# A change to a kernel

A Trainium2 kernel in raw Bass. Each change is traced through the code before it is run; then its result is given, and at the end why.

## The inputs

From the reference program:

~~~python
kernel_name = 'mk_adaln_ffn_d1_seqx_r4_c95fc1'
~~~

The reference program's inputs, by name, type and shape:

~~~text
x: float32 [32, 64, 1024]
itok_B_8_3872: int32 [32]
L0_cond_log_dt: float32 [64]
L0_cond_C: float32 [64, 64, 2]
L0_cond_log_A_real: float32 [64, 64]
L0_cond_A_imag: float32 [64, 64]
L0_cond_D: float32 [64]
L0_ffn_gate_qweight: int32 [128, 2752]
L0_ffn_gate_scales: float16 [8, 2752]
L0_ffn_gate_zeros: int32 [8, 344]
L0_ffn_up_qweight: int32 [128, 2752]
L0_ffn_up_scales: float16 [8, 2752]
L0_ffn_up_zeros: int32 [8, 344]
L0_ffn_down_qweight: int32 [344, 1024]
L0_ffn_down_scales: float16 [22, 1024]
L0_ffn_down_zeros: int32 [22, 128]
~~~

## The kernel

This version passes the check below. Parts that the changes do not touch are left out, as marked.

~~~python
from contextlib import ExitStack
import numpy as np
import concourse.bass as bass
from concourse import mybir
F32 = mybir.dt.float32
F32R = mybir.dt.float32r
F16 = mybir.dt.float16
BF16 = mybir.dt.bfloat16
I32 = mybir.dt.int32
U16 = mybir.dt.uint16
ALU = mybir.AluOpType
ACT = mybir.ActivationFunctionType
P = 128
B, H, L = 32, 64, 1024
NS = 64
HID, INTER, PACK, GROUP = 1024, 2752, 8, 128
KT = L // P
# ... lines 18 to 30 stand in the diff
TAIL = NT - 1
M_TAIL = INTER - TAIL * P
TILES = 2 * NT
NH = HID // P
ROWS = G * NT
LAG = 11
QRING = 4
# ... lines 38 to 40 left out
TWO_PI = 2 * np.pi
PI1 = 6.28125
PI2 = float(np.float32(int((TWO_PI - PI1) * 2 ** 21) / 2 ** 21))
PI3 = float(np.float32(TWO_PI - PI1 - PI2))
LN2 = float(np.log(2))
LN2_1 = 0.693359375
LN2_2 = float(np.float32(LN2 - LN2_1))
PI_BELOW = float(np.nextafter(np.float32(np.pi), np.float32(0)))
C_B, C_A, C_LCOL = 0, 32, 64
C_OFFR, C_OFFR_T, C_OFFL, C_OFFL_T, C_NHPI = 72, 73, 74, 75, 76
# ... lines 51 to 59 stand in the diff
    t[:, C_OFFL] = np.where(real, np.pi / 2, np.pi)
    t[:, C_OFFL_T] = np.where(real, 0.25, 0.5)
# ... lines 62 to 68 stand in the diff
    def inc(self, ins):
        ins.then_inc(self.sem, 1)
        self.n += 1
    def value(self):
        return self.n
def is_tail(tau):
    return tau % NT == TAIL
# ... lines 76 to 79 left out
def down_at(tau, hid):
    n = NH * tau + hid
    return n + turns_before(n)
# ... lines 83 to 86 left out
def load_at(m, tau):
    if m in ("g", "u"):
        return "gu".index(m) if tau == 0 else 2 * tau + full_before(tau) - 1 + "gu".index(m)
    ahead = 0 if tau + 1 == TILES else 1 if is_tail(tau + 1) else 2
    return 2 * tau + full_before(tau + 1) + 1 + ahead
# ... lines 92 to 97 stand in the diff
            return ctx.enter_context(nc.sbuf_tensor(name, shape, dt))
        def sem(name):
            return ctx.enter_context(nc.semaphore(name))
        pair = [ctx.enter_context(nc.psum_tensor(f"pair{i}", [P, 2, 512], F32)) for i in range(4)]
        bank = [pair[i // 2][:, i % 2, :] for i in range(8)]
# ... lines 103 to 116 stand in the diff
            k_sb = sbo("k_sb", [32, HC, 32])
            par = sbo("par", [P, 4, H])
            zero = sbo("zero", [H, P])
            ident = sbo("ident", [P, P])
            with ExitStack() as early:
                def sbe(name, shape, dt=F32):
                    return early.enter_context(nc.sbuf_tensor(name, shape, dt))
                logs = sbe("logs", [H, 1 + NS])
                exps = sbe("exps", [H, 1 + NS])
                power = sbe("power", [H, 1 + NS])
                power_i = sbe("power_i", [H, 1 + NS], I32)
                rest = sbe("rest", [H, 1 + NS])
                c_in = sbe("c_in", [H, NS, 2])
                ai_in = sbe("ai_in", [H, NS])
                dt, eA = exps[:, 0:1], exps[:, 1:1 + NS]
                (are, are_arg, aim, exp_are, half_aim, arg_s, arg_c, sn, cs, em1, t1, t2, t3, zr, zi, inv) = (
                    sbe(n, [H, NS]) for n in ("are", "are_arg", "aim", "exp_are", "half_aim", "arg_s", "arg_c", "sn",
                                              "cs", "em1", "t1", "t2", "t3", "zr", "zi", "inv"))
            y_nat = sbo("y_nat", [P, 2, KT, P])
            tab = sbo("tab", [P, C_N])
# ... lines 137 to 143 stand in the diff
            s_rows = sbo("s_rows", [P, 3, 2, P], F16)
            s_full = sbo("s_full", [P, 3, 2, P])
            s_none = sbo("s_none", [P, 2, 2, P])
            s_inv = s_none[:].rearrange("p m a n -> p (m a n)")[:, 0:2 * ROWS].rearrange("p (m r) -> p m r", m=2)
            z_rows = sbo("z_rows", [P, 3, 2, P // PACK], I32)
            z_one = sbo("z_one", [P, 3, 2, P], BF16)
        with ExitStack() as half_2:
            y2 = half_2.enter_context(nc.sbuf_tensor("y2", [P, KT, HALF], F32))
        o16 = sb("o16", [P, NH, HALF], F16)
        x_fin = sb("x_fin", [P, 4, HID])
        acc = sb("acc", [P, NH, HALF])
        sil = sb("sil", [P, 2, 512])
        mid_h = sb("mid_h", [P, 2, HALF], F32R)
        mid_l = sb("mid_l", [P, 2, HALF], F32R)
        w = {m: [None, sb(f"w{m}1", [P, G, P], F32R)] for m in ("g", "u")}
        w["d"] = [sb("wd0", [P, HID], F32R), None]
        q_in = [sb(f"q_in{i}", [P, G, P], I32) for i in range(2)]
        w["g"][0], w["u"][0] = sb("wg0", [P, G, P], F32R), sb("wu0", [P, G, P], F32R)
        z_in = [sb(f"z_in{i}", [P, G, P], BF16) for i in range(2)]
        q_in += [sb(f"q_in{i}", [P, G, P], I32) for i in range(2, QRING)]
        z_in += [sb(f"z_in{i}", [P, G, P], BF16) for i in range(2, QRING)]
        w["d"][1] = sb("wd1", [P, HID], F32R)
        ai_loaded, c_loaded, d_loaded = sem("ai_loaded"), sem("c_loaded"), sem("d_loaded")
        tab_in, ident_in_sb, lens_in = sem("tab_in"), sem("ident_in_sb"), sem("lens_in")
        x_loaded = [sem(f"x_loaded{i}") for i in range(NG)]
        logs_in, u_all_ready = sem("logs_in"), sem("u_all_ready")
        t_loaded = [sem(f"t_loaded{i}") for i in range(TRING)]
        k_stored, zero_stored, const_ready = sem("k_stored"), sem("zero_stored"), sem("const_ready")
        dve_step = sem("dve_step")
# ... lines 173 to 185 stand in the diff
        q_loaded = [sem(f"q_loaded{i}") for i in range(QRING)]
        q_shifted, centered = sem("q_shifted"), sem("centered")
        gate_mm, gate_scaled, up_mm, up_scaled = sem("gate_mm"), sem("gate_scaled"), sem("up_mm"), sem("up_scaled")
        mid_done, midh_done, midl_done = sem("mid_done"), sem("midh_done"), sem("midl_done")
        down_mm, down_taken = sem("down_mm"), sem("down_taken")
        x2_cast, x2_split = sem("x2_cast"), sem("x2_split")
        o16_done = [sem("o16_done0"), sem("o16_done1")]
        x_fin_in = [sem(f"x_fin_in{i}") for i in range(8)]
        out_ready, out_stored = sem("out_ready"), [sem(f"out_stored{i}") for i in range(4)]
        gate_ps, down_ps, up_ps = pair[0], [pair[1], pair[2]], pair[3]
        def x_rows(g):
            return bass.AP(x.tensor, g * (HG * L), [[H * L, B], [L, HG], [1, L]])
        def x_in(g):
            return u_all[:, g].rearrange("p c r -> p (c r)")
        def x_slot(hf, tt):
            if hf == 1 and tt >= 4:
                return q_in[tt - 4][:].rearrange("p g n -> p (g n)").bitcast(F32)
# ... lines 203 to 205 left out
        def _(sp):
            sp.dma_start(logs[:, 0:1], log_dt.rearrange("(h o) -> h o", o=1)).then_inc(logs_in, 16)
            sp.dma_start(logs[:, 1:1 + NS], log_A).then_inc(logs_in, 16)
            sp.dma_start(ai_in[:], A_imag).then_inc(ai_loaded, 16)
            sp.dma_start(tab[:], ctab).then_inc(tab_in, 16)
            sp.dma_start(x_in(0), x_rows(0)).then_inc(x_loaded[0], 16)
            sp.dma_start(ident[:], ident_in).then_inc(ident_in_sb, 16)
# ... lines 213 to 219 stand in the diff
            sp.wait_ge(zero_stored, 16)
# ... lines 221 to 227 stand in the diff
                for hh in range(HG):
# ... lines 229 to 235 stand in the diff
                for m, s in ((0, gs), (1, us)):
                    sp.dma_start(s_rows[:, m, 0, :],
                                 bass.AP(s.tensor, 0, [[P, 16], [INTER, G], [1, P]])).then_inc(rows_in, 16)
                    sp.dma_start(s_rows[0:5 * G, m, 1, :],
                                 bass.AP(s.tensor, 16 * P, [[P, 5], [INTER, G], [1, P]])).then_inc(rows_in, 16)
                    sp.dma_start(s_rows[5 * G:6 * G, 0, 1, M_TAIL * m:M_TAIL * m + M_TAIL],
                                 bass.AP(s.tensor, TAIL * P, [[INTER, G], [1, M_TAIL]])).then_inc(rows_in, 16)
                sp.dma_start(s_rows[:, 2, 0, :], bass.AP(ds.tensor, 0, [[P, P], [1, P]])).then_inc(rows_in, 16)
                sp.dma_start(s_rows[0:ROWS - P, 2, 1, :],
                             bass.AP(ds.tensor, P * P, [[P, ROWS - P], [1, P]])).then_inc(rows_in, 16)
                zw, row = P // PACK, INTER // PACK
                for m, z in ((0, gz), (1, uz)):
                    sp.dma_start(z_rows[:, m, 0, :],
                                 bass.AP(z.tensor, 0, [[zw, 16], [row, G], [1, zw]])).then_inc(rows_in, 16)
                    sp.dma_start(z_rows[0:5 * G, m, 1, :],
                                 bass.AP(z.tensor, 16 * zw, [[zw, 5], [row, G], [1, zw]])).then_inc(rows_in, 16)
                    sp.dma_start(z_rows[5 * G:6 * G, 0, 1, zw // 2 * m:zw // 2 * m + zw // 2],
                                 bass.AP(z.tensor, TAIL * zw, [[row, G], [1, zw // 2]])).then_inc(rows_in, 16)
                sp.dma_start(z_rows[:, 2, 0, :], bass.AP(dz.tensor, 0, [[zw, P], [1, zw]])).then_inc(rows_in, 16)
                sp.dma_start(z_rows[0:ROWS - P, 2, 1, :],
                             bass.AP(dz.tensor, P * zw, [[zw, ROWS - P], [1, zw]])).then_inc(rows_in, 16)
            sp.dma_start(shifts[:], stab).then_inc(shifts_in, 16)
# ... lines 258 to 314 stand in the diff
                if tau + 1 < TILES:
                    load_weights("g", tau + 1)
                    if not is_tail(tau + 1):
                        load_weights("u", tau + 1)
                load_weights("d", tau)
                if tau == NT + 1:
                    sp.wait_ge(x2_split, KT)
# ... lines 322 to 337 left out
            sp.wait_ge(centered, loads)
# ... lines 339 to 343 left out
                else:
                    sp.wait_ge(down_taken, turn_at(1, tt // 2) + 1)
                store_out(1, tt)
            for tt in range(4):
# ... lines 348 to 358 stand in the diff
                pool.tensor_tensor(xs[:, 1, :, here], y_nat[:, g % 2], xs[:, 0, :, here].bitcast(F32), ALU.subtract
                                   ).then_inc(x1_split, 1)
            def split_mid(tau):
                n = M_TAIL if is_tail(tau) else P
                pool.wait_ge(mid_done, tau + 1)
                if tau >= 2:
                    pool.wait_ge(down_mm, down_at(tau - 2, NH - 1) + 1)
# ... lines 366 to 373 stand in the diff
                                   ).then_inc(x2_split, 1)
            def cast_out(hid):
                pool.wait_ge(x2_split, KT)
                pool.wait_ge(down_taken, down_at(TAIL, hid) + 1)
                pool.tensor_copy(o16[:, hid, :], acc[:, hid, :]).then_inc(o16_done[0], 1)
            for tau in range(TILES):
                if tau == TAIL:
# ... lines 381 to 383 left out
                if tau == TAIL:
# ... lines 385 to 392 left out
        def _(act):
            act.wait_ge(ident_in_sb, 16)
            act.copy(ident16[:], ident[:]).then_inc(ident16_ready, 1)
# ... lines 396 to 403 left out
            def functions_right(c):
                n = CHUNKS[c][1]
                act.wait_ge(f_args, c * 5 + 4)
                act.activation(e_r[:, 0:n], e_r[:, 0:n], ACT.Exp).then_inc(f_done, 1)
                act.wait_ge(f_args, c * 5 + 5)
                act.activation(e_l[:, 0:n], e_l[:, 0:n], ACT.Exp).then_inc(f_done, 1)
                act.wait_ge(f_args, c * 5 + 6)
                act.activation(s_r[:, 0:n], s_r[:, 0:n], ACT.Sin).then_inc(f_done, 1)
            def functions_left(c):
                n = CHUNKS[c][1]
                act.wait_ge(f_args, c * 5 + 7)
# ... lines 415 to 457 stand in the diff
                        functions_right(c)
                    if c < NCH and g % 4 == 1:
                        functions_left(c)
                    if g < HALF_G:
                        act.wait_ge(y_ready, 2 * g + 2)
                        act.copy(xs[:, 0, :, P * g:P * g + P], y_nat[:, g % 2]).then_inc(x1_cast, 1)
            def scale_gate(tau, g):
                hf, t = divmod(tau, NT)
                for tb in range(2):
                    act.wait_ge(gate_mm, 2 * (G * tau + g) + tb + 1)
                    act.activation(gate_ps[:, tb, :], gate_ps[:, tb, :], ACT.Copy,
                                   scale=ratio[:, 0, G * t + g:G * t + g + 1]).then_inc(gate_scaled, 1)
            def take_gate(tau):
                hf, t = divmod(tau, NT)
                if tau:
                    act.wait_ge(midl_done, tau)
                n, to = (M_TAIL, P - M_TAIL) if t == TAIL else (P, 0)
                for tb in range(2):
                    act.wait_ge(gate_mm, 2 * (G * tau + G - 1) + tb + 1)
                    act.activation(sil[to:to + n, tb, :], gate_ps[0:n, tb, :], ACT.Silu,
                                   scale=ratio[0:n, 0, G * t + G - 1:G * t + G]).then_inc(gate_scaled, 1)
            def scale_up(tau, g):
                hf, t = divmod(tau, NT)
                for tb in range(2):
                    act.wait_ge(up_mm, 2 * (G * full_before(tau) + g) + tb + 1)
                    act.activation(up_ps[:, tb, :], up_ps[:, tb, :], ACT.Copy,
                                   scale=ratio[:, 1, G * t + g:G * t + g + 1]).then_inc(up_scaled, 1)
            for tau in range(TILES):
                for g in range(G):
# ... lines 487 to 490 left out
                    if tau == TAIL:
                        act.copy(xs[:, 0, g, :], y2[:, g, :]).then_inc(x2_cast, 1)
                    if g < G - 1 and not is_tail(tau):
                        scale_up(tau, g)
            for hid in range(NH):
                act.wait_ge(down_taken, down_at(TILES - 1, hid) + 1)
                act.copy(o16[:, hid, :], acc[:, hid, :]).then_inc(o16_done[1], 1)
        @block.vector
        def _(dve):
# ... lines 500 to 575 left out
            def wide(v, c):
                h0, n = CHUNKS[c]
# ... lines 578 to 580 left out
            def arguments(c):
                n = CHUNKS[c][1]
                if c:
                    dve.wait_ge(lr_ready, c)
                    dve.wait_ge(k_mm, c)
                dve.tensor_tensor(e_r[:, 0:n], wide(0, c), exponents(C_B, c), ALU.mult).then_inc(f_args, 1)
                dve.tensor_tensor(e_l[:, 0:n], wide(0, c), exponents(C_A, c), ALU.mult).then_inc(f_args, 1)
                dve.tensor_tensor(th_r[:, 0:n], wide(1, c), exponents(C_B, c), ALU.mult)
                do(dve.tensor_tensor(th_l[:, 0:n], wide(1, c), exponents(C_A, c), ALU.mult))
# ... lines 590 to 596 left out
            def reduce_right(c):
                n = CHUNKS[c][1]
                reduce(s_r[:, 0:n], th_r[:, 0:n], turns[:, 0:n], C_OFFR, C_OFFR_T)
                dve.tensor_scalar(s_r[:, 0:n], s_r[:, 0:n], -PI_BELOW, None, ALU.max).then_inc(f_args, 1)
            def reduce_left(c):
                n = CHUNKS[c][1]
                a, b = p_1[:, 0:n], p_2[:, 0:n]
                reduce(a, th_l[:, 0:n], turns[:, 0:n], C_OFFL, C_OFFL_T)
                do(dve.tensor_scalar(a, a, -PI_BELOW, None, ALU.max))
                do(dve.scalar_tensor_tensor(out=b, in0=a, scalar=-1.0, in1=a, op0=ALU.mult, op1=ALU.max))
                dve.sem_inc(f_args, 2)
            def combine(c):
                n = CHUNKS[c][1]
                a, b = p_1[:, 0:n], p_2[:, 0:n]
                dve.wait_ge(f_done, c * 5 + 8)
                dve.tensor_tensor(right[:, 0:n], e_r[:, 0:n], s_r[:, 0:n], ALU.mult)
                do(dve.tensor_tensor(a, a, wide(2, c), ALU.mult))
                do(dve.tensor_tensor(b, b, wide(3, c), ALU.mult))
                do(dve.tensor_tensor(a, a, b, ALU.subtract))
                dve.tensor_tensor(left[:, 0:n], a, e_l[:, 0:n], ALU.mult).then_inc(lr_ready, 1)
            def take_kernel(c):
                h0, n = CHUNKS[c]
                dve.wait_ge(k_mm, c + 1)
# ... lines 620 to 627 stand in the diff
                for k in range(2):
                    here = 0 if g < HALF_G else P * (g - HALF_G)
                    rows = y_nat[:, g % 2] if g < HALF_G else y2[:]
                    dve.wait_ge(conv_mm, g * HG + 2 * k + 2)
                    dve.tensor_tensor(
                        rows[:, :, here:here + P].rearrange("p c (b h) -> p h c b", h=HG)[:, 2 * k:2 * k + 2],
                        conv_ps[g % 2][k].rearrange("p (h c b) -> p h c b", h=2, c=KT),
                        bass.AP(mask_t[:].tensor, 0, [[KT * B, P], [0, 2], [B, KT], [1, B]]),
                        ALU.mult).then_inc(y_ready, 1)
            def unpack_rows():
                dve.wait_ge(rows_in, 16 * 16)
                words = z_rows[:].bitcast(U16).rearrange("p m a w -> p (m a w)")
                raw = z_one[:].bitcast(U16).rearrange("p m a n -> p (m a n)")
                for a in range(4):
                    ins = dve.tensor_scalar(raw.rearrange("p (w a) -> p w a", a=4)[:, :, a], words, 4 * a, 15,
                                            ALU.logical_shift_right, ALU.bitwise_and)
                do(ins)
                dve.tensor_scalar(z_one[:].rearrange("p m a n -> p (m a n)"), raw, 1.0, None, ALU.add
                                  ).then_inc(z_ready, 1)
                do(dve.tensor_scalar(s_none[:], s_rows[:, 0:2], 0.0, TINY, ALU.is_equal, ALU.mult))
                dve.tensor_copy(s_full[:, 2], s_rows[:, 2]).then_inc(s_ready, 1)
                dve.tensor_tensor(s_full[:, 0:2], s_rows[:, 0:2], s_none[:], ALU.add).then_inc(s_ready, 1)
            def take_scales():
                dve.wait_ge(s_turned, 1)
                do(dve.tensor_copy(s_turn[:, 0:2], s_ps[0].rearrange("p (m r) -> p m r", m=2)[:, :, 0:ROWS]))
                do(dve.tensor_copy(s_turn[:, 2], s_ps[1][:, 0:ROWS]))
                do(dve.reciprocal(s_inv, s_turn[:, 0:2]))
                by_group = [v.rearrange("p m (t g) -> p (m t) g", g=G) for v in (ratio[:], s_turn[:, 0:2], s_inv)]
                do(dve.tensor_tensor(by_group[0][:, :, 0:G - 1], by_group[1][:, :, 0:G - 1], by_group[2][:, :, 1:G],
                                     ALU.mult),
# ... lines 658 to 680 stand in the diff
                    dve.wait_ge(up_mm, 2 * G * full_before(tau - 1))
# ... lines 682 to 689 stand in the diff
            def multiply(tau):
                hf, t = divmod(tau, NT)
                dve.wait_ge(gate_scaled, 2 * G * (tau + 1))
                if t == TAIL:
                    n0 = P - M_TAIL
                    dve.scalar_tensor_tensor(out=sil[0:M_TAIL], in0=gate_ps[n0:P],
# ... lines 696 to 701 left out
            def take_down(tau, hid):
                hf, t = divmod(tau, NT)
                at = down_at(tau, hid)
                ps = down_ps[at % 2][:].rearrange("p a b -> p (a b)")
                scale = s_down[:, NH * t + hid:NH * t + hid + 1]
                dve.wait_ge(down_mm, at + 1)
                if t == 0:
                    if hf == 1:
                        dve.wait_ge(o16_done[0], hid + 1)
                    dve.tensor_scalar(acc[:, hid, :], ps, scale, None, ALU.mult).then_inc(down_taken, 1)
                else:
                    dve.wait_ge(down_taken, down_at(tau - 1, hid) + 1)
                    dve.scalar_tensor_tensor(out=acc[:, hid, :], in0=ps, scalar=scale, in1=acc[:, hid, :],
                                             op0=ALU.mult, op1=ALU.add).then_inc(down_taken, 1)
            def finish(hf, j):
                at = turn_at(hf, j)
                dve.wait_ge(down_mm, at + 1)
                for i in range(2):
                    tt = 2 * j + i
                    dve.wait_ge(x_fin_in[tt if hf else tt % 4], 48 if hf and tt < 4 else 16 if hf else 16 * (tt // 4 + 1))
                    to = x_slot(hf, tt)
                    dve.tensor_tensor(to, down_ps[at % 2][:, i, :].bitcast(F16), to, ALU.add
                                      ).then_inc(out_ready if i == 0 else down_taken, 1)
            dve.wait_ge(tab_in, 16)
            arguments(0)
            reduce_right(0)
            reduce_left(0)
            combine(0)
            dve.wait_ge(lens_in, 16)
            do(dve.tensor_copy(lens[:], lens_i[:]))
# ... lines 732 to 767 stand in the diff
                        multiply(tau - 1)
                    n = G * tau + g - LAG
                    if n >= 0:
# ... lines 771 to 773 left out
                    if tau + 1 < TILES:
                        if g == 1:
                            shift("g", tau + 1)
# ... lines 777 to 783 left out
                    if g == 5:
                        shift("d", tau)
                    if g == 6:
                        center("d", tau)
# ... lines 788 to 790 left out
            for j in range(4):
                finish(1, j)
        @block.tensor
# ... lines 794 to 814 stand in the diff
                if c:
                    pe.wait_ge(k_sb_ready, c)
                for h in range(CHUNKS[c][1]):
                    mm = pe.matmul(k_ps[0:32, 32 * h:32 * h + 32], left[:, h, :], right[:, h, :],
                                   start=True, stop=True)
                mm.then_inc(k_mm, 1)
# ... lines 821 to 840 stand in the diff
            def turn_scales():
                pe.wait_ge(s_ready, 2)
                for m in range(3):
                    to = s_ps[m // 2][:, 256 * (m % 2):256 * (m % 2) + ROWS]
                    pe.transpose(to[:, 0:P], s_full[:, m, 0, :], ident[:])
# ... lines 846 to 861 stand in the diff
                if g == 0:
                    pe.wait_ge(centered, load_at("g", tau) + 1)
                    if tau == 0:
                        pe.wait_ge(x1_split, HALF_G)
                    if tau and is_tail(tau - 1):
# ... lines 867 to 869 left out
                for tb in range(2):
                    if G * tau + g:
                        pe.wait_ge(gate_scaled, 2 * (G * tau + g) - 1 + tb)
                    for part in range(2):
                        mm = pe.matmul(gate_ps[:, tb, :], w["g"][tau % 2][:, g, :],
                                       xs[:, part, g, 512 * tb:512 * tb + 512],
                                       start=g == 0 and part == 0, stop=part == 1, skip_group_check=g > 0)
                    mm.then_inc(gate_mm, 1)
            def up(tau, g):
# ... lines 879 to 882 left out
                for tb in range(2):
                    if g:
                        pe.wait_ge(up_scaled, 2 * ((G - 1) * full_before(tau) + g) - 1 + tb)
                    for part in range(2):
                        mm = pe.matmul(up_ps[:, tb, :], w["u"][tau % 2][:, g, :],
                                       xs[:, part, g, 512 * tb:512 * tb + 512],
# ... lines 889 to 904 stand in the diff
                if j == 0:
                    pe.wait_ge(o16_done[hf], NH)
                    pe.wait_ge(ident16_ready, 1)
                pe.wait_ge(down_taken, at - 1)
                for i in range(2):
                    to = down_ps[at % 2][:, i, :].bitcast(F16)
                    for hid in range(NH):
                        mm = pe.transpose(to[:, P * hid:P * hid + P],
                                          o16[:, hid, P * (2 * j + i):P * (2 * j + i) + P], ident16[:])
                mm.then_inc(down_mm, 1)
            pe.wait_ge(y_ready, 2 * NG)
# ... lines 916 to 940 left out
        args.append(nc.dram_tensor(name, a.shape, mybir.dt.from_np(a.dtype), kind="ExternalInput").ap())
# ... lines 942 to 950 left out
~~~

## The check

Each version is built for the chip and then run in the instruction-level simulator with its race detector on. The run must end, and the outputs must be finite and agree with the reference within bounds. A version can fail by a data race, a semaphore race, a deadlock, NaN or inf, wrong values, a read of memory that it has not written, or a refusal by the build. The simulator fills memory that was never written with NaN and refuses most reads of bytes that still belong to an earlier tile. The race detector takes semaphore waits and drains, with what follows from them, as order. Queue order serves between TensorE's matmuls and transposes, except in the row-tile case below; on another engine it does not order a compute instruction's write after an earlier compute instruction's read, whatever the distance. It also counts as data races, when nothing orders them, two engines on one PSUM bank and 32-partition quadrant, reads included; two matmuls from different row tiles of one tiling mode into one bank and quadrant; and two Pool instructions in which different Q7 cores both read or both write the same 16 partitions, the cores being counted from each operand's start partition. A wait on an engine's compute instruction covers its earlier compute instructions. Most reads of SBUF or PSUM bytes last written under another tensor's name are refused, padding included.

## Change 1, to the kernel above

~~~diff
--- before.py
+++ after.py
@@ -18,13 +18,13 @@
 HG = 4
 NG = H // HG
 HC = 16
-CHUNKS = ((0, 4), (4, 4), (8, 8), (16, 16), (32, 16), (48, 16))
+CHUNKS = ((0, 8), (8, 8), (16, 16), (32, 16), (48, 16))
 NCH = len(CHUNKS)
-AHEAD = 3
+AHEAD = 2
 TOK = B * H
 HALF = TOK // 2
 HALF_G = NG // 2
-KPAD = P + L
+KPAD = L + P
 TRING = 8
 G = 8
 NT = 22
@@ -51,9 +51,9 @@
 C_N = 80
 def const_table():
     t = np.zeros((P, C_N), np.float32)
-    t[:, C_B:C_B + 32] = np.arange(32)
-    t[:, C_A:C_A + 32] = 32 * np.arange(32)
-    t[:, C_LCOL:C_LCOL + KT] = P * np.arange(KT)[None, :] + np.arange(P)[:, None]
+    t[:, C_B:C_B + 32] = np.arange(32)[::-1]
+    t[:, C_A:C_A + 32] = 32 * np.arange(32)[::-1]
+    t[:, C_LCOL:C_LCOL + KT] = P * np.arange(KT)[None, :] + np.arange(P)[::-1, None]
     real = np.arange(P) < NS
     t[:, C_OFFR] = np.where(real, np.pi / 2, 0)
     t[:, C_OFFR_T] = np.where(real, 0.25, 0)
@@ -62,7 +62,8 @@
     t[:, C_NHPI] = -np.pi / 2
     return t
 def shift_table():
-    return (4 * (np.arange(P) % PACK)).astype(np.int32)[:, None]
+    p = np.arange(P)
+    return (4 * np.stack([(P - 1 - p) % PACK, p % PACK], 1)).astype(np.int32)
 class Count:
     def __init__(self, sem):
         self.sem, self.n = sem, 0
@@ -92,6 +93,7 @@
 def build_program(nc, x, itok, log_dt, C, log_A, A_imag, D, gq, gs, gz, uq, us, uz, dq, ds, dz,
                   ctab, stab, ident_in, out):
     kpad = nc.dram_tensor("kernel_padded", (H, KPAD), F32, kind="Internal").ap()
+    rows_back = nc.dram_tensor("rows_backwards", (2, HID // PACK, INTER), I32, kind="Internal").ap()
     zscr = nc.dram_tensor("zeros_plus_one", (3, ROWS, P), BF16, kind="Internal").ap()
     with ExitStack() as ctx:
         def sb(name, shape, dt=F32):
@@ -103,14 +105,13 @@
         xs = sb("xs", [P, 2, KT, HALF], F32R)
         ratio = sb("ratio", [P, 2, ROWS])
         s_down = sb("s_down", [P, ROWS])
-        shifts = sb("shifts", [P, 1], I32)
+        shifts = sb("shifts", [P, 2], I32)
         ident16 = sb("ident16", [P, P], F16)
         with ExitStack() as over:
             def sbo(name, shape, dt=F32):
                 return over.enter_context(nc.sbuf_tensor(name, shape, dt))
             u_all = sbo("u_all", [P, NG, KT, P])
             toep = sbo("toep", [P, TRING, L])
-            x_rev = toep[:, 4:8, :]
             (e_r, e_l, th_r, th_l, turns, s_r, p_1, p_2) = (
                 sbo(n, [P, HC, 32]) for n in ("e_r", "e_l", "th_r", "th_l", "turns", "s_r", "p_1", "p_2"))
             right, left = th_r, th_l
@@ -137,7 +138,7 @@
             lens_i = sbo("lens_i", [P, B], I32)
             lens = sbo("lens", [P, B])
             mask_t = sbo("mask_t", [P, KT, B])
-            d_row = sbo("d_row", [1, H])
+            d_row = sbo("d_row", [32, H])
             with ExitStack() as once:
                 par_h = once.enter_context(nc.sbuf_tensor("par_h", [H, 4, 2, NS], F32))
             s_turn = sbo("s_turn", [P, 3, ROWS])
@@ -173,13 +174,13 @@
         f_args, f_done = sem("f_args"), sem("f_done")
         par_ready, par_turned = sem("par_ready"), sem("par_turned")
         lr_ready, k_mm, k_sb_ready = sem("lr_ready"), sem("k_mm"), sem("k_sb_ready")
-        rev_ready = sem("rev_ready")
+        d_clear, rows_back_in = sem("d_clear"), sem("rows_back_in")
         u_turned, conv_mm, y_ready = sem("u_turned"), sem("conv_mm"), sem("y_ready")
         x1_cast, x1_split = sem("x1_cast"), sem("x1_split")
         rows_clear, rows_in, s_ready, s_turned = sem("rows_clear"), sem("rows_in"), sem("s_ready"), sem("s_turned")
         z_ready, z_stored, shifts_in, ident16_ready = (
             sem("z_ready"), sem("z_stored"), sem("shifts_in"), sem("ident16_ready"))
-        turn_ps = [bank[0:2], bank[2:4]]
+        turn_ps = bank[0:2]
         conv_ps = [bank[2:4], bank[4:6]]
         k_ps, par_ps = bank[6], bank[7]
         s_ps = bank[0:2]
@@ -213,7 +214,8 @@
             sp.dma_start(x_in(1), x_rows(1)).then_inc(x_loaded[1], 16)
             sp.dma_start(c_in[:], C).then_inc(c_loaded, 16)
             sp.dma_start(x_in(2), x_rows(2)).then_inc(x_loaded[2], 16)
-            sp.dma_start(d_row[:], D.rearrange("(o h) -> o h", o=1)).then_inc(d_loaded, 16)
+            sp.wait_ge(d_clear, 1)
+            sp.dma_start(d_row[31:32, :], D.rearrange("(o h) -> o h", o=1)).then_inc(d_loaded, 16)
             sp.dma_start(lens_i[:], bass.AP(itok.tensor, 0, [[0, P], [1, B]])).then_inc(lens_in, 16)
             for g in range(3, NG):
                 sp.dma_start(x_in(g), x_rows(g)).then_inc(x_loaded[g], 16)
@@ -221,7 +223,7 @@
             def store_kernels(c):
                 h0, n = CHUNKS[c]
                 sp.wait_ge(k_sb_ready, c + 1)
-                dst = bass.AP(kpad.tensor, h0 * KPAD + P, [[32, 32], [KPAD, n], [1, 32]])
+                dst = bass.AP(kpad.tensor, h0 * KPAD, [[32, 32], [KPAD, n], [1, 32]])
                 sp.dma_start(dst, k_sb[:, 0:n, :]).then_inc(k_stored, 16)
                 sp.wait_ge(k_stored, 16 * (c + 1))
             def load_toeplitz(g):
@@ -229,7 +231,7 @@
                     slot = HG * (g % 2) + hh
                     if g >= 2:
                         sp.wait_ge(conv_mm, (g - 2) * HG + hh + 1)
-                    src = bass.AP(kpad.tensor, (g * HG + hh) * KPAD + 1, [[1, P], [1, L]])
+                    src = bass.AP(kpad.tensor, (g * HG + hh) * KPAD, [[1, P], [1, L]])
                     sp.dma_start(toep[:, slot, :], src).then_inc(t_loaded[slot], 16)
             def load_rows():
                 sp.wait_ge(rows_clear, 2)
@@ -258,57 +260,72 @@
             load_rows()
             store_kernels(0)
             load_toeplitz(0)
+            load_toeplitz(1)
             store_kernels(1)
-            sp.wait_ge(u_turned, NG)
-            load_toeplitz(1)
-            store_kernels(2)
-            sp.wait_ge(z_ready, 1)
-            for part, n in ((0, P), (1, ROWS - P)):
-                sp.dma_start(zscr[:, P * part:P * part + n, :].rearrange("m r n -> r m n"),
-                             z_one[0:n, :, part, :]).then_inc(z_stored, 16)
-            for g in range(NG - 2):
-                if g % 4 == 2 and AHEAD + g // 4 < NCH:
-                    store_kernels(AHEAD + g // 4)
-                load_toeplitz(g + 2)
             loads = 0
+            def turn_rows(r):
+                for e, q in ((0, gq), (1, uq)):
+                    sp.dma_start(bass.AP(rows_back.tensor, (e * (HID // PACK) + 15 - r) * INTER,
+                                         [[16 * INTER, G], [INTER // 2, 2], [1, INTER // 2]]),
+                                 bass.AP(q.tensor, r * INTER, [[16 * INTER, G], [INTER // 2, 2], [1, INTER // 2]])
+                                 ).then_inc(rows_back_in, 16)
             def load_weights(m, tau):
                 nonlocal loads
                 hf, t = divmod(tau, NT)
-                slot, n = loads % QRING, P
+                slot = loads % QRING
                 if loads >= QRING:
                     sp.wait_ge(centered, loads - QRING + 1)
                 loads += 1
                 rows = 16 * INTER
-                if m == "d":
-                    n = M_TAIL if t == TAIL else P
-                    sp.dma_start(q_in[slot][0:n].rearrange("p g n -> p (g n)"),
-                                 bass.AP(dq.tensor, 16 * t * HID, [[HID, n // PACK], [0, PACK], [1, HID]])
+                if m == "d" and t == TAIL:
+                    for part in range(2):
+                        sp.dma_start(q_in[slot][M_TAIL * part:M_TAIL * part + M_TAIL].rearrange("p g n -> p (g n)"),
+                                     bass.AP(dq.tensor, 16 * t * HID, [[HID, M_TAIL // PACK], [0, PACK], [1, HID]])
+                                     ).then_inc(q_loaded[slot], 16)
+                elif m == "d":
+                    sp.dma_start(q_in[slot][:].rearrange("p g n -> p (g n)"),
+                                 bass.AP(dq.tensor, 16 * t * HID, [[HID, P // PACK], [0, PACK], [1, HID]])
                                  ).then_inc(q_loaded[slot], 16)
                 elif t == TAIL:
-                    for e, q in ((0, gq), (1, uq)):
+                    for e in range(2):
                         for g in range(G):
                             sp.dma_start(q_in[slot][:, g, M_TAIL * e:M_TAIL * e + M_TAIL],
-                                         bass.AP(q.tensor, P * t + rows * g,
+                                         bass.AP(rows_back.tensor, e * (HID // PACK) * INTER + P * t + rows * g,
                                                  [[INTER, 16], [0, PACK], [1, M_TAIL]])
                                          ).then_inc(q_loaded[slot], 16)
                 else:
-                    q = gq if m == "g" else uq
+                    e = "gu".index(m)
                     for g in range(G):
                         sp.dma_start(q_in[slot][:, g, :],
-                                     bass.AP(q.tensor, P * t + rows * g, [[INTER, 16], [0, PACK], [1, P]])
+                                     bass.AP(rows_back.tensor, e * (HID // PACK) * INTER + P * t + rows * g,
+                                             [[INTER, 16], [0, PACK], [1, P]])
                                      ).then_inc(q_loaded[slot], 16)
-                sp.dma_start(z_in[slot][0:n].rearrange("p g n -> p (g n)"),
-                             bass.AP(zscr.tensor, ("gud".index(m) * ROWS + G * t) * P, [[0, n], [1, G * P]])
+                sp.dma_start(z_in[slot][:].rearrange("p g n -> p (g n)"),
+                             bass.AP(zscr.tensor, ("gud".index(m) * ROWS + G * t) * P, [[0, P], [1, G * P]])
                              ).then_inc(q_loaded[slot], 16)
+            for g in range(NG - 2):
+                if g % 4 == 2 and AHEAD + g // 4 < NCH:
+                    store_kernels(AHEAD + g // 4)
+                if g == NG - 4:
+                    sp.wait_ge(k_mm, NCH)
+                    sp.wait_ge(z_stored, 32)
+                    sp.wait_ge(rows_back_in, 16 * 32)
+                    load_weights("g", 0)
+                    load_weights("u", 0)
+                load_toeplitz(g + 2)
+                if g < 8:
+                    for r in (2 * g, 2 * g + 1):
+                        turn_rows(r)
+                if g == 5:
+                    sp.wait_ge(z_ready, 1)
+                    for part, n in ((0, P), (1, ROWS - P)):
+                        sp.dma_start(zscr[:, P * part:P * part + n, :].rearrange("m r n -> r m n"),
+                                     z_one[0:n, :, part, :]).then_inc(z_stored, 16)
             def load_x(hf, tt):
                 sp.dma_start(x_slot(hf, tt), x_rows(hf * HALF_G + tt)).then_inc(x_fin_in[tt if hf else tt % 4], 16)
             def store_out(hf, tt):
                 dst = bass.AP(out.tensor, (hf * HALF_G + tt) * (HG * L), [[H * L, B], [L, HG], [1, L]])
                 sp.dma_start(dst, x_slot(hf, tt)).then_inc(out_stored[tt % 4], 16)
-            sp.wait_ge(k_mm, NCH)
-            sp.wait_ge(z_stored, 32)
-            load_weights("g", 0)
-            load_weights("u", 0)
             sp.wait_ge(y_ready, 2 * NG)
             sp.wait_ge(x1_split, HALF_G)
             for tau in range(TILES):
@@ -348,11 +365,12 @@
                 sp.wait_ge(out_stored[tt], 16 * 4)
         @block.gpsimd
         def _(pool):
+            pool.memset(d_row[:], 0.0).then_inc(d_clear, 1)
             pool.memset(zero[:], 0.0).then_inc(const_ready, 1)
             pool.memset(s_rows[:], 1.0).then_inc(rows_clear, 1)
             pool.memset(z_rows[:], 0).then_inc(rows_clear, 1)
             pool.wait_ge(const_ready, 1)
-            pool.dma_start(kpad[:, 0:P], zero[:]).then_inc(zero_stored, 16)
+            pool.dma_start(kpad[:, L:KPAD], zero[:]).then_inc(zero_stored, 16)
             for g in range(HALF_G):
                 pool.wait_ge(x1_cast, g + 1)
                 here = slice(P * g, P * g + P)
@@ -366,8 +384,10 @@
                 whole = sil[0:n].rearrange("p a b -> p (a b)")
                 pool.tensor_copy(mid_h[0:n, tau % 2], whole).then_inc(midh_done, 1)
                 pool.wait_ge(midh_done, tau + 1)
-                pool.tensor_tensor(mid_l[0:n, tau % 2], whole, mid_h[0:n, tau % 2].bitcast(F32), ALU.subtract
-                                   ).then_inc(midl_done, 1)
+                low = mid_h[M_TAIL:P, tau % 2] if is_tail(tau) else mid_l[:, tau % 2]
+                pool.tensor_tensor(low, whole, mid_h[0:n, tau % 2].bitcast(F32), ALU.subtract).then_inc(midl_done, 1)
+                if is_tail(tau):
+                    pool.wait_ge(midl_done, tau + 1)
             def split_x2(kt):
                 pool.wait_ge(x2_cast, kt + 1)
                 pool.tensor_tensor(xs[:, 1, kt, :], y2[:, kt, :], xs[:, 0, kt, :].bitcast(F32), ALU.subtract
@@ -415,43 +435,24 @@
                 act.activation(p_1[:, 0:n], p_1[:, 0:n], ACT.Sin).then_inc(f_done, 1)
                 act.wait_ge(f_args, c * 5 + 8)
                 act.activation(p_2[:, 0:n], p_2[:, 0:n], ACT.Sin, bias=tab[:, C_NHPI:C_NHPI + 1]).then_inc(f_done, 1)
-            def reverse(g):
-                act.wait_ge(x_loaded[g], 16)
-                if g >= 4:
-                    act.wait_ge(u_turned, g - 3)
-                act.copy(x_rev[:, g % 4, :].rearrange("p (c l) -> p c l", c=KT)[:, :, ::-1],
-                         x_in(g).rearrange("p (c l) -> p c l", c=KT)).then_inc(rev_ready, 1)
             def take_turned(g):
-                act.wait_ge(u_turned, g + 1)
                 for k in range(2):
+                    act.wait_ge(u_turned, 2 * g + k + 1)
                     act.copy(u_all[:, g, 4 * k:4 * k + 4, :].rearrange("p c (h b) -> p c h b", h=HG),
-                             turn_ps[g % 2][k].rearrange("p (c b h) -> p c h b", c=4, h=HG)).then_inc(u_all_ready, 1)
-            reverse(0)
-            reverse(1)
+                             turn_ps[k].rearrange("p (c b h) -> p c h b", c=4, h=HG)).then_inc(u_all_ready, 1)
+            take_turned(0)
             functions_first(0)
-            reverse(2)
-            take_turned(0)
-            reverse(3)
             take_turned(1)
             functions_first(1)
             functions_first(2)
-            for g in range(4, 7):
-                reverse(g)
-                take_turned(g - 2)
+            for g in range(2, 8):
+                take_turned(g)
             functions_right(0)
             functions_left(0)
-            for g in range(7, 11):
-                reverse(g)
-                take_turned(g - 2)
+            for g in range(8, NG):
+                take_turned(g)
             functions_right(1)
             functions_left(1)
-            for g in range(11, NG):
-                reverse(g)
-                take_turned(g - 2)
-            for g in range(NG - 2, NG):
-                take_turned(g)
-            functions_right(2)
-            functions_left(2)
             for g in range(NG):
                 for c in (AHEAD + g // 4,):
                     if c < NCH and g % 4 == 0:
@@ -620,8 +621,8 @@
                 if c > 0:
                     dve.wait_ge(k_stored, c * 16)
                 do(dve.tensor_copy(k_sb[:, 0:n], k_ps[0:32, 0:32 * n].rearrange("p (h b) -> p h b", h=n)))
-                d_piece = bass.AP(d_row[:].tensor, h0, [[H, 1], [1, n], [1, 1]])
-                dve.tensor_tensor(k_sb[0:1, 0:n, 0:1], k_sb[0:1, 0:n, 0:1], d_piece, ALU.add).then_inc(k_sb_ready, 1)
+                d_piece = bass.AP(d_row[:].tensor, h0, [[H, 32], [1, n], [1, 1]])
+                dve.tensor_tensor(k_sb[:, 0:n, 31:32], k_sb[:, 0:n, 31:32], d_piece, ALU.add).then_inc(k_sb_ready, 1)
             def take_conv(g):
                 if 2 <= g < HALF_G:
                     dve.wait_ge(x1_split, g - 1)
@@ -658,23 +659,20 @@
                    dve.tensor_copy(by_group[0][:, :, G - 1:G], by_group[1][:, :, G - 1:G]),
                    dve.tensor_copy(s_down[:], s_turn[:, 2]))
             loads = 0
-            def shift_weights(n=P):
+            def shift_weights(m):
                 nonlocal loads
                 slot = loads % QRING
-                slot_loads = loads // QRING
                 dve.wait_ge(q_loaded[slot], q_due[slot])
                 loads += 1
-                dve.tensor_scalar(q_in[slot][0:n], q_in[slot][0:n], shifts[0:n, 0:1], 15,
+                dve.tensor_scalar(q_in[slot][:], q_in[slot][:], shifts[:, m == "d":1 + (m == "d")], 15,
                                   ALU.logical_shift_right, ALU.bitwise_and).then_inc(q_shifted, 1)
             q_due = [0] * QRING
             def shift(m, tau):
-                n = M_TAIL if m == "d" and is_tail(tau) else P
-                parts = 2 if m == "d" else 2 * G + 1 if is_tail(tau) else G + 1
+                parts = (1 if m == "d" else G) * (1 + is_tail(tau)) + 1
                 q_due[loads % QRING] += 16 * parts
-                shift_weights(n)
+                shift_weights(m)
             def center(m, tau):
                 slot = (loads - 1) % QRING
-                n = M_TAIL if m == "d" and is_tail(tau) else P
                 if tau >= 2 and m == "g":
                     dve.wait_ge(gate_mm, 2 * G * (tau - 1))
                 if tau >= 2 and m == "u":
@@ -682,8 +680,7 @@
                 if tau >= 2 and m == "d":
                     dve.wait_ge(down_mm, down_at(tau - 2, NH - 1) + 1)
                 dve.wait_ge(q_shifted, loads)
-                to = w[m][tau % 2][0:n]
-                q, z = q_in[slot][0:n], z_in[slot][0:n]
+                to, q, z = w[m][tau % 2][:], q_in[slot][:], z_in[slot][:]
                 if m == "d":
                     q, z = q.rearrange("p g n -> p (g n)"), z.rearrange("p g n -> p (g n)")
                 dve.tensor_tensor(to, q, z, ALU.subtract).then_inc(centered, 1)
@@ -732,36 +729,32 @@
             for c in range(KT):
                 dve.tensor_scalar(mask_t[:, c, :], lens[:], col(C_LCOL + c), None, ALU.is_gt)
             dve.wait_ge(d_loaded, 16)
-            for c in range(AHEAD):
-                if c:
+            take_kernel(0)
+            arguments(1)
+            reduce_right(1)
+            reduce_left(1)
+            combine(1)
+            take_kernel(1)
+            for g in range(NG):
+                c = AHEAD + g // 4
+                if g % 4 == 0 and c < NCH:
                     arguments(c)
                     reduce_right(c)
+                if g % 4 == 1 and c < NCH:
                     reduce_left(c)
                     combine(c)
-                take_kernel(c)
-            unpack_rows()
-            for hc in range(NG // 4):
-                for q in range(4):
-                    g = hc * 4 + q
-                    c, last = AHEAD + hc, hc == NG // 4 - 1
-                    if q == 0 and not last:
-                        arguments(c)
-                        reduce_right(c)
-                    if q == 1 and not last:
-                        reduce_left(c)
-                    if q == 2 and not last:
-                        take_kernel(c)
-                    if q == 1 and not last:
-                        combine(c)
-                    take_conv(g)
-                    if g == 3:
-                        take_scales()
-                    if last and q in (1, 2):
-                        m = "gu"[q - 1]
-                        if q == 1:
-                            dve.wait_ge(shifts_in, 16)
-                        shift(m, 0)
-                        center(m, 0)
+                if g % 4 == 2 and c < NCH:
+                    take_kernel(c)
+                take_conv(g)
+                if g == 3:
+                    unpack_rows()
+                if g == 5:
+                    take_scales()
+                if g == 13:
+                    dve.wait_ge(shifts_in, 16)
+                if g in (13, 14):
+                    shift("gu"[g - 13], 0)
+                    center("gu"[g - 13], 0)
             for tau in range(TILES):
                 for g in range(G):
                     if g == 0 and tau:
@@ -794,21 +787,23 @@
         def _(pe):
             pe.wait_ge(ident_in_sb, 16)
             def turn(g):
-                pe.wait_ge(rev_ready, g + 1)
-                if g >= 2:
-                    pe.wait_ge(u_all_ready, g * 2 - 2)
-                for c in range(KT):
-                    mm = pe.transpose(turn_ps[g % 2][c // 4][:, P * (c % 4):P * (c % 4) + P],
-                                      x_rev[:, g % 4, P * c:P * c + P], ident[:])
-                mm.then_inc(u_turned, 1)
-            for g in range(5):
+                for k in range(2):
+                    if k == 0:
+                        pe.wait_ge(x_loaded[g], 16)
+                    if g:
+                        pe.wait_ge(u_all_ready, 2 * g + k - 1)
+                    for c in range(4 * k, 4 * k + 4):
+                        mm = pe.transpose(turn_ps[k][:, P * (c % 4):P * (c % 4) + P], x_in(g)[:, P * c:P * c + P],
+                                          ident[:])
+                    mm.then_inc(u_turned, 1)
+            for g in range(8):
                 turn(g)
             pe.wait_ge(par_ready, 8)
             for v in range(4):
                 mm = pe.transpose(par_ps[:, v * H:(v + 1) * H], par_h[:, v, :, :].rearrange("p n s -> p (n s)"),
                                   ident[0:H, 0:H])
             mm.then_inc(par_turned, 1)
-            for g in range(5, 8):
+            for g in range(8, 13):
                 turn(g)
             def multiply_kernel(c):
                 pe.wait_ge(lr_ready, c + 1)
@@ -821,20 +816,22 @@
             def convolve(hc, q):
                 g, half_ = hc * 4 + q, q % 2
                 for hh in range(HG):
-                    if g == 1 and hh == 1:
-                        multiply_kernel(2)
-                    if q == 2 and hh == 1 and AHEAD + hc < NCH:
+                    if g == 0 and hh == 2:
+                        multiply_kernel(1)
+                    if q == 2 and hh == 2 and AHEAD + hc < NCH:
                         multiply_kernel(AHEAD + hc)
                     n = HG * g + hh
                     slot, k = n % TRING, hh // 2
                     pe.wait_ge(t_loaded[slot], 16 * (n // TRING + 1))
+                    if hh == 0:
+                        pe.wait_ge(u_all_ready, 2 * g + 2)
                     if hh % 2 == 0 and g >= 2:
                         pe.wait_ge(y_ready, g * 2 + k - 3)
                     base = 256 * (hh % 2)
                     for d in range(KT):
                         mm = pe.matmul(
                             conv_ps[half_][k][:, base + B * d:base + 256],
-                            toep[:, slot, P * d:P * d + P],
+                            toep[:, slot, P * (KT - 1 - d):P * (KT - d)],
                             u_all[:, g, 0:KT - d, B * hh:B * hh + B],
                             start=(d == 0), stop=(d == KT - 1))
                     mm.then_inc(conv_mm, 1)
@@ -846,16 +843,12 @@
                     mm = pe.transpose(to[:, P:ROWS], s_full[0:ROWS - P, m, 1, :], ident[0:ROWS - P, 0:ROWS - P])
                 mm.then_inc(s_turned, 1)
             multiply_kernel(0)
-            for g in range(8, 12):
+            for g in range(13, NG):
                 turn(g)
-            multiply_kernel(1)
-            for g in range(12, NG):
-                turn(g)
-            pe.wait_ge(u_all_ready, 2 * NG)
             for hc in range(NG // 4):
                 for q in range(4):
                     convolve(hc, q)
-                    if hc == 0 and q == 2:
+                    if 4 * hc + q == 4:
                         turn_scales()
             def gate(tau, g):
                 hf, t = divmod(tau, NT)
@@ -889,16 +882,18 @@
                                        start=g == 0 and part == 0, stop=part == 1, skip_group_check=g > 0)
                     mm.then_inc(up_mm, 1)
             def down(tau, hid):
-                n, at = M_TAIL if is_tail(tau) else P, down_at(tau, hid)
+                at = down_at(tau, hid)
                 if hid == 0:
                     pe.wait_ge(centered, load_at("d", tau) + 1)
                     pe.wait_ge(midl_done, tau + 1)
                 if at >= 2:
                     pe.wait_ge(down_taken, at - 1)
+                parts = (mid_h,) if is_tail(tau) else (mid_h, mid_l)
                 for tb in range(2):
-                    for part, mid in enumerate((mid_h, mid_l)):
-                        mm = pe.matmul(down_ps[at % 2][:, tb, :], w["d"][tau % 2][0:n, P * hid:P * hid + P],
-                                       mid[0:n, tau % 2, 512 * tb:512 * tb + 512], start=part == 0, stop=part == 1)
+                    for part, mid in enumerate(parts):
+                        mm = pe.matmul(down_ps[at % 2][:, tb, :], w["d"][tau % 2][:, P * hid:P * hid + P],
+                                       mid[:, tau % 2, 512 * tb:512 * tb + 512],
+                                       start=part == 0, stop=part == len(parts) - 1)
                 mm.then_inc(down_mm, 1)
             def turn_out(hf, j):
                 at = turn_at(hf, j)
~~~

### Trace

1. The diff in order.
- Constants: `CHUNKS` becomes five (8,8,16,16,16), `AHEAD` 2, and `KPAD` stays 1152.
- Tables: `C_B`, `C_A` and `C_LCOL` are reversed, and the shift table gets two columns.
- Buffers: DRAM `rows_back` is new, `shifts` is [P,2], `x_rev` is gone, `d_row` is [32,H]. Semaphores `d_clear` and `rows_back_in` replace `rev_ready`. `turn_ps` is banks 0 and 1.
- SP: D goes to row 31, kpad has its kernel first and zeros last, weights come from `rows_back`, tail `d` is loaded twice, and first weights load at g=12.
- Pool: `d_row` memset, zeros to `kpad[:, L:]`, tail low part into `mid_h[64:128]`.
- ACT: `reverse` removed, `take_turned` works by half.
- DVE: D add on column 31, new shift and center ranges, new order.
- PE: transposes in place, new convolution slices, `down` over 128 rows.

2. Is the convolution still right? `k_sb[m,h,b]` has lag 32(31-m)+(31-b), stored at 32m+b, so kpad position p has lag 1023-p. `toep[p,j]` holds lag 1023-p-j. The slice for d starts at 128(7-d), so output row m gets lag 127+128d-p-m, which is output time 127-m. For d=7 the slice starts at 0. For d=0, j up to 1023 and p=127 reads position 1150, below 1152. Positions from 1024 on are zeros, which is causality. `dst` starts at h0*KPAD and `zero_stored` is awaited. The y rows are reversed within each 128.

3. Does everything after it agree? The mask column is `P*c + 127-p`, which matches. `turn_rows(r)` puts row 16g+r at 16g+15-r. Partition p then reads original row 15-p//8, with nibble (127-p)%8 from column 0. That is hidden index 127-p, the same as y. The `d` weights contract over INTER, not reversed, and use column 1 = p%8. Lag 0 sits at position 1023, so D belongs at row 31, column 31.

4. `d_row`: Pool clears all 32 rows and increments `d_clear`, SP waits for 1 and writes row 31, DVE waits `d_loaded` 16. Rows 0..30 are therefore zero and ordered, and `do(...)` separates the copy from the add.

5. Can ACT overwrite x that PE still reads? `take_turned` k=0 writes `u_all[:,g,0:4]`, columns 0..511 of `x_in(g)`, after `u_turned` 2g+1. PE's k=1 transposes read columns 512..1023, so they are disjoint. For the bank, PE waits `u_all_ready` 2g+k-1, exactly ACT's read of (g-1,k): g=1 waits 1 and 2, g=8 waits 15 and 16, g=15 waits 29 and 30. The halves use different banks.

6. The removed `pe.wait_ge(u_all_ready, 2 * NG)` guarded data and banks. For data, `convolve` waits 2g+2 at hh=0. For banks, `turn_scales` writes banks 0 and 1 after g=4, when only 10 has been awaited explicitly there. Could ACT still be reading turn 15? `multiply_kernel(1)` at g=0, hh=2 waits `lr_ready` 2. That comes from `combine(1)`, which waits `f_done` 13, incremented by `functions_left(1)` after `take_turned(15)` on ACT. A wait on an engine's compute instruction covers its earlier compute instructions, so the reads are finished.

7. Deadlock at start. ACT stops in `functions_right(0)` after take 7; PE by then needs 15 and 16 for turn 8 and has issued the par transposes before it. DVE can form arguments(0). ACT continues, PE reaches turn 12, then `multiply_kernel(0)`. DVE's `take_kernel(0)` gives `k_sb_ready` 1, and SP loads heads 0..7 (chunk 0 covers 8). PE turns 13..15 release `functions_right(1)`. `combine(1)` releases the multiply in convolve 0, whose hh 0 and 1 need slots 0 and 1 only.

8. Later chunks: chunk 2 is multiplied in convolve 2, chunk 3 in 6, chunk 4 in 10. SP stores them at g=2, 6, 10, just before toeplitz 4, 8, 12 (heads 16, 32, 48). DVE `combine(2)` at g=1 needs ACT past `y_ready` 2, given by `take_conv(0)`. `unpack_rows` follows take_conv(3), PE's scale turn follows convolve 4, and `take_scales` follows take_conv(5). SP's `z_ready` wait at g=5 comes after toeplitz 7. No cycle appears.

9. Do the early weight loads hit live bytes? Offsets from `u_all`: u_all 65536, toep to 98304, eight 2048-byte work buffers to 114688, k_sb to 116736, par, zero and ident to 118784. In the second layout q_in0 and q_in1 are 98304..106496, wg0/wu0 106496..114688, z_in0 over k_sb, z_in1 over par, zero and ident. Toep is untouched.

10. At g=12 SP has `k_mm` 5 (emitted in convolve 10), which covers left/right, the last `combine`, ACT's functions, and all ident transposes including `turn_scales`. k_sb was read by store 4, with `k_stored` 80 awaited. zero is closed by `zero_stored`. `z_stored` 32 and `rows_back_in` 512 = 16 rows times 2 times 16 come earlier in the SP loop. DVE writes wg0 only after `q_loaded`, hence after the same `k_mm`.

11. Counts of `q_loaded`: normal g/u 8+1=9, tail g/u 16+1=17, normal d 2, tail d 2+1=3. The expression `(1 or 8) * (1 + is_tail) + 1` gives 2, 3, 9, 17. Both halves of a tail `d` slot hold the 64 real rows, and z is broadcast to 128.

12. Tail `down`: rows 0..63 of `mid_h` are the high part, 64..127 the low part, against duplicated weights, so one K=128 matmul gives the sum. At tau 21 and 43 PE waits `midl_done` tau+1. The Pool low write starts at partition 64 with inputs at 0, so its cores differ from those of a full-height instruction there. Before it stands the `midh_done` wait, after it `midl_done`. The old reader of the slot is covered by `down_mm` of tau-2. The Trainium skill states no rule in its GPSIMD reference against different start partitions, and the check's own core counting allows for them.

13. `s_turn` overlays `par_h`. DVE writes it after `s_turned`, a later PE instruction than the par transposes, so the old reads are closed. `s_inv` over `s_none` is closed by `s_ready` then `s_turned`. The int32 scalar column is [P,1], and new DRAM copies stay inside rows.

14. Nothing found fails. The riskiest access is z_in1 over ident at g=12, closed by `sp.wait_ge(k_mm, NCH)`, then the banks of `turn_scales`, closed by the `lr_ready` chain. What remains is the Pool write at partition 64. The forecast is a pass.

Verdict before the run: it passes the check (chance of passing: 84 in 100).

### Result

The version passed the check.

## Why change 1 passed

A near version deadlocked:

~~~text
DeadlockException: Deadlock detected!
simulate(): machine quiescent with 29 timeline(s) still parked — deadlock:
  core 0 I-1360: parked on SemWait { wait: SyncWait { sync_type: semaphore, id: 148, ant_name: Some("x1_cast"), wait_mode: sem_ge_imm, wait_value: Some(7), wait_reg: None }, receive_overhead_ns: 35 }
  core 0 I-1750: parked on SemWait { wait: SyncWait { sync_type: semaphore, id: 147, ant_name: Some("y_ready"), wait_mode: sem_ge_imm, wait_value: Some(14), wait_reg: None }, receive_overhead_ns: 8 }
[cut]
~~~

From that version to this one:

~~~diff
--- before.py
+++ after.py
@@ -849,5 +849,5 @@
                 for q in range(4):
                     convolve(hc, q)
-                    if g == 4:
+                    if 4 * hc + q == 4:
                         turn_scales()
             def gate(tau, g):
~~~

The easiest break was the hand-over of the scales from PE to DVE. DVE runs `take_scales()` after `take_conv(5)` and waits there for `s_turned` 1. Only `turn_scales()` increments `s_turned`. `if 4 * hc + q == 4:` runs it after `convolve(1, 0)`. By then its own wait, `s_ready` 2, can be met, since DVE runs `unpack_rows()` after `take_conv(3)` and that needs convolutions 0 to 3 and the loaded rows, and no `s_turned`. No cycle forms.

The near version tested `g == 4`. In that scope `g` is left over from `for g in range(13, NG):`, so it stays 15; the `g` inside `convolve` is local. `turn_scales()` never ran, and DVE stopped in `take_scales()` after twelve `y_ready` increments. The message fits: `y_ready` 14 is ACT's wait `2 * g + 2` at g=6, and `x1_cast` 7 is Pool's wait `g + 1` at g=6, which ACT would have met next. DVE's own parked wait is not in the printed part, so that link is likely, read from the code.

The deciding rule comes from the code: a wait needs an increment that is really issued, and a Python loop variable keeps its last value.

On a chip. No chip run of this version is shown, and a pass in the simulator leaves that open.

The trace in hindsight. The forecast was right. Step 8 decided it, with "PE's scale turn follows convolve 4": true, but stated without testing which variable the condition uses, the one point on which the near version failed.

Step 1 is false in "weights come from `rows_back`": only gate and up weights do, and `d` still reads `dq.tensor`. Steps 3 and 11 are unaffected. Step 6 is false in "only 10 has been awaited explicitly there": `turn(15)` has already waited for `u_all_ready` 30, as step 5 says, so only ACT's two reads of turn 15 were open, and the `lr_ready` chain closes those.

The recounted numbers stand: `u_all_ready` waits 29 and 30 at g=15, `f_done` 13, `k_stored` 80, `rows_back_in` 512, `q_loaded` parts 9, 17, 2 and 3, and z_in1 at 116736 to 118784.

Steps 7 and 10 rest partly on left-out lines (`functions_first`, the body of `wide`). The pass settles, for the simulator, step 12's doubt about the Pool write at partition 64.

To carry over. When a call that gives the only increment of a semaphore moves under a new loop condition, check that each name in the condition belongs to that loop and is not left over from an earlier one, and that the condition is true once before the waiter needs it.
